# A change to a kernel

A Trainium2 kernel in raw Bass. Each change is traced through the code before it is run; then its result is given, and at the end why.

## The inputs

From the reference program:

~~~python
kernel_name = 'mk_adj_preln_d1_adj_r2_a637f5'
_drawn_inputs = setup_inputs
def setup_inputs(seed: int=0):
    np.random.seed(seed)
    _w = jnp.asarray
    def _rec_inputs():
        import jax
        import jax.numpy as jnp
        _gk = jax.random.key(seed)
        x = -0.0005207 + 1.001 * jax.random.normal(jax.random.fold_in(_gk, 1), (4096, 256), jnp.float32)
        _a = jax.random.bernoulli(jax.random.fold_in(_gk, 2), 0.00390625, (4096, 4096))
        _af = _a.astype(jnp.float32)
        adj = _af
        return (x, adj)
    x, adj = _rec_inputs()
    def _L0_gnn_setup():
        import jax, jax.numpy as jnp
        import numpy as np
        N = 2048
        INPUT_DIM = 256
        KEY_DIM = 64
        OUT_DIM = 256
        N_HEADS = 8
        IDENTITY_BIAS = 0.01
        MASK_VAL = 1e+16
        def _xavier(key, shape, gain=np.sqrt(2.0)):
            std = gain * np.sqrt(2.0 / (shape[-2] + shape[-1]))
            return jax.random.normal(key, shape, dtype=jnp.float32) * np.float32(std)
        key = jax.random.key(seed)
        kx, ka, kk, kq, kv, ko = jax.random.split(key, 6)
        node_matrix = jax.random.normal(kx, (N, INPUT_DIM), dtype=jnp.float32)
        adjacency_matrix = jax.random.bernoulli(ka, 0.01, (N, N)).astype(jnp.float32)
        Wks = _xavier(kk, (N_HEADS, INPUT_DIM, KEY_DIM))
        Wqs = _xavier(kq, (N_HEADS, INPUT_DIM, KEY_DIM))
        Wvs = _xavier(kv, (N_HEADS, INPUT_DIM, KEY_DIM))
        Wo = _xavier(ko, (N_HEADS, KEY_DIM, OUT_DIM))
        return {'node_matrix': node_matrix, 'adjacency_matrix': adjacency_matrix, 'Wks': Wks, 'Wqs': Wqs, 'Wvs': Wvs, 'Wo': Wo}
    _L0_gnn_all = _L0_gnn_setup()
    _L0_gnn_in = {k: v for k, v in _L0_gnn_all.items() if k in ('Wks', 'Wqs', 'Wvs', 'Wo')}
    del _L0_gnn_all
    return {'x': x, 'adj': adj, 'L0_gnn_Wks': _L0_gnn_in['Wks'], 'L0_gnn_Wqs': _L0_gnn_in['Wqs'], 'L0_gnn_Wvs': _L0_gnn_in['Wvs'], 'L0_gnn_Wo': _L0_gnn_in['Wo']}
def setup_inputs(seed=0):
    import zlib
    import numpy as np
    out = dict(_drawn_inputs(seed))
    spreads = {}
    factors = {}
    for name, (base, spread) in spreads.items():
        noise = np.random.default_rng([zlib.crc32(name.encode()), seed]).standard_normal(out[name].shape)
        drawn = base * np.exp(spread * noise) if base else spread * noise
        out[name] = jnp.asarray(drawn.astype(out[name].dtype))
    for name, factor in factors.items():
        out[name] = (out[name] * factor).astype(out[name].dtype)
    return out
~~~

## The kernel

This version passes the check below. Lines that stand in the diff are not repeated here, as marked.

~~~python
from contextlib import ExitStack
import concourse.bass as bass
from concourse import mybir
from concourse.alu_op_type import AluOpType as ALU
ACT = mybir.ActivationFunctionType
AX_X = mybir.AxisListType.X
F32 = mybir.dt.float32
F32R = mybir.dt.float32r
BF16 = mybir.dt.bfloat16
N, D, HEADS, KD = 4096, 256, 8, 64
P = 128
DC = D // P
GROUP = 4
GROUPS = HEADS // GROUP
QT = 2
QW = QT * P
PAIRS = N // QW
STEPS = PAIRS * GROUP
MT = N // P
SLOT = 1024
SPT = N // SLOT
SLOTS = QT * SPT
TS = MT // 2
# ... lines 24 to 29 stand in the diff
MASK_VAL = 1e16
LOWEST = -3.0e38
PLAN = [1, 2, 3, 4, 5, 6, 7, None]
QUERY_AT = 3
START = 1
def count(i, h, per, extra):
    return i * (GROUP * per) + (h * per + extra)
# ... lines 37 to 197 stand in the diff
                body(i, h, True, True)
        for h in range(GROUP):
            body(PAIRS - 1, h, h + 1 < GROUP, h + 2 < GROUP)
    with nc.Block() as block:
        @block.sync
        def _(sp):
            def load_hq(i):
                sp.dma_start(hq[:, :, :], hT[:, :, bass.ds(i * QW, QW)]).then_inc(hq_in, 16)
            def load_base(i):
                sp.dma_start(acc[:, :, :], base[bass.ds(i * QW, QW), :].rearrange("(a p) d -> p a d", p=P)).then_inc(base_in, 16)
# ... lines 208 to 214 stand in the diff
                sp.wait_ge(q_proj, count(i, 4, 1, 0))
                load_hq(i + 1)
                store(i)
                load_base(i + 1)
            store(PAIRS - 1)
# ... lines 220 to 245 stand in the diff
                pe.wait_ge(q_lo, count(i, h, 1, 0))
# ... lines 247 to 254 stand in the diff
                    pe.wait_ge(q_hi, count(i, h, 1, 1))
                    pe.wait_ge(q_lo, count(i, h, 1, 1))
                if not (first and j < 2):
                    pe.wait_ge(slot_masked, count(i, h, SLOTS, j - 1))
# ... lines 259 to 265 stand in the diff
                if s % 4 == 0:
                    pe.wait_ge(probs_ready, count(i, h, SLOTS, SPT + s // 4 + 1))
                pe.wait_ge(pt_dve if s % 2 else pt_act, count(i, h, TS // 2, s // 2 + START))
                for a in range(2):
                    for q in range(QT):
                        col = (2 * s + a) * P
                        last = nc.tensor.transpose(psT[s % 2][:, a * QW + q * P:a * QW + (q + 1) * P],
                                                   S[:, h % 2, q, col:col + P], ident[:, :])
                last.then_inc(transposed, 1)
            def values(i, h, s):
                pe.wait_ge(pt_dve if s % 2 else pt_act, count(i, h, TS // 2, s // 2 + 1 + START))
                if s == 0:
                    pe.wait_ge(o_ready, count(i, h, 1, START))
                for a in range(2):
                    last = nc.tensor.matmul(psO[a * KD:(a + 1) * KD, 0:QW], V[:, 2 * s + a, h * KD:(h + 1) * KD],
                                            PT[:, s % RING, a * QW:(a + 1) * QW], start=(s == 0), stop=(s == TS - 1))
                last.then_inc(pt_free, 1)
            def project(i, h, nxt2):
                pe.wait_ge(o_ready, count(i, h, 1, 1 + START))
                pe.wait_ge(head_added, count(i, h, 1, START))
                if nxt2:
                    pe.wait_ge(q_lo, count(i, h, 1, 3))
                for q in range(QT):
                    last = nc.tensor.matmul(psP[:, q * D:(q + 1) * D], O[:, q * P:(q + 1) * P], wo[:, h, :], start=True, stop=True)
                last.then_inc(projected, 1)
            def step(i, h, nxt, nxt2):
                i1, h1 = (i, h + 1) if h + 1 < GROUP else (i + 1, 0)
                i2, h2 = (i, h + 2) if h + 2 < GROUP else (i + 1, h + 2 - GROUP)
                for c, j in enumerate(PLAN):
                    if nxt and j is not None:
                        scores(i1, h1, j)
                    transposes(i, h, 2 * c)
                    if c:
                        values(i, h, 2 * c - 2)
# ... lines 300 to 325 stand in the diff
                part = S[:, h % 2, q, k * SLOT:(k + 1) * SLOT]
                nc.scalar.activation(part, part, ACT.Exp, bias=negm[:, h % 2, q:q + 1],
                                     accum_out=sums[:, h % 2, q, k:k + 1]).then_inc(probs_ready, 1)
            def step(i, h, nxt, nxt2):
                i1, h1 = (i, h + 1) if h + 1 < GROUP else (i + 1, 0)
                i2, h2 = (i, h + 2) if h + 2 < GROUP else (i + 1, h + 2 - GROUP)
                for c in range(TS // 2):
                    s = 2 * c
                    act.wait_ge(transposed, count(i, h, TS, s + 1))
                    act.wait_ge(pt_free, count(i, h, TS, s + 1))
                    nc.scalar.activation(PT[:, s % RING, :], psT[0][:, :], ACT.Copy).then_inc(pt_act, 1)
                    if c % 2 == 0 and c < 6:
# ... lines 338 to 344 stand in the diff
                    exps(i1, h1, 1, 0)
# ... lines 346 to 365 stand in the diff
                    dve.wait_ge(bias_ready, i * QT + (q + 1))
                wait_apart(dve, scores_ready, count(i, h, SLOTS, j + 1), dve_passed)
                part = S[:, h % 2, q, k * SLOT:(k + 1) * SLOT]
                nc.vector.tensor_tensor_reduce(out=part, in0=psS[j % 2][:, :], in1=B[:, q, k * SLOT:(k + 1) * SLOT],
                                               scale=SCALE, scalar=LOWEST, op0=ALU.add, op1=ALU.max,
                                               accum_out=mx[:, h % 2, q, k:k + 1]).then_inc(slot_masked, 1)
                if k == SPT - 1:
                    dve.wait_ge(slot_masked, count(i, h, SLOTS, j + 1))
                    own = S[:, h % 2, q, bass.ds(i * QW + q * P, P)]
                    nc.vector.tensor_tensor(own, own, diag[:, :], ALU.add)
                    nc.vector.tensor_reduce(negm[:, h % 2, q:q + 1], mx[:, h % 2, q, :], AX_X, ALU.max,
                                            negate=True).then_inc(row_ready, 1)
            def denominators(i, h):
                dve.wait_ge(probs_ready, count(i, h, SLOTS, SLOTS))
                nc.vector.tensor_reduce(den[:, :], sums[:, h % 2, :, :], AX_X, ALU.add).then_inc(summed, 1)
                dve.wait_ge(summed, count(i, h, 1, 1))
                nc.vector.reciprocal(rden[:, :], den[:, :]).then_inc(den_ready, 1)
            def add_head(i, h):
                dve.wait_ge(projected, count(i, h, 1, 1 + START))
                dve.wait_ge(den_ready, count(i, h, 1, 1))
                if h == 0:
                    dve.wait_ge(base_in, i * 16 + 16)
                else:
                    dve.wait_ge(head_added, count(i, h, 1, START))
                if h == GROUP - 1:
                    dve.wait_ge(stored, i * 16 + 16 * START)
                dst = res if h == GROUP - 1 else acc
                for q in range(QT):
                    last = nc.vector.scalar_tensor_tensor(out=dst[:, q, :], in0=psP[:, q * D:(q + 1) * D],
                                                          scalar=rden[:, q:q + 1], in1=acc[:, q, :],
                                                          op0=ALU.mult, op1=ALU.add)
                last.then_inc(head_added, 1)
            def step(i, h, nxt, nxt2):
                i1, h1 = (i, h + 1) if h + 1 < GROUP else (i + 1, 0)
                i2, h2 = (i, h + 2) if h + 2 < GROUP else (i + 1, h + 2 - GROUP)
                for c, j in enumerate(PLAN):
                    if nxt and j is not None:
                        mask(i1, h1, j)
                    s = 2 * c + 1
# ... lines 405 to 420 stand in the diff
            steps(dve, step)
def build(nc, x, adj, Wk, Wq, Wv, Wo, out):
    hT = nc.dram_tensor("hT_scratch", [P, DC, N], F32, kind="Internal").ap()
    partial = nc.dram_tensor("partial_scratch", [N, D], F32, kind="Internal").ap()
    with ExitStack() as ctx:
        def sb(name, shape, dt=F32):
            return ctx.enter_context(nc.sbuf_tensor(name, shape, dt))
        def sem(name):
            return ctx.enter_context(nc.semaphore(name))
        K2 = sb("K2", [P, GROUP, N], F32R)
        V = sb("V", [P, MT, GROUP * KD])
# ... lines 432 to 441 stand in the diff
        res = sb("res", [P, QT, D])
        ident = sb("ident", [P, P])
        notI = sb("notI", [P, P], BF16)
        diag = sb("diag", [P, P])
        mx = sb("mx", [P, 2, QT, SPT])
        negm = sb("negm", [P, 2, QT])
# ... lines 448 to 467 stand in the diff
            def _(pool):
                nc.gpsimd.memset(ident[:, :], 0.0).then_inc(ones_set, 1)
                nc.gpsimd.memset(notI[:, :], 1.0).then_inc(ones_set, 1)
                nc.gpsimd.memset(diag[:, :], 0.0).then_inc(ones_set, 1)
                pool.wait_ge(ones_set, 3)
                for m, fill in ((ident, 1.0), (notI, 0.0), (diag, IDENTITY_BIAS)):
# ... lines 474 to 485 stand in the diff
    from concourse.bass_utils import run_bass_kernel_spmd
    nc = bacc.Bacc("TRN2", target_bir_lowering=False, num_devices=1)
    arrays, args = {}, []
    for name, a in (("x", x), ("adj", adj), ("Wk", L0_gnn_Wks), ("Wq", L0_gnn_Wqs), ("Wv", L0_gnn_Wvs), ("Wo", L0_gnn_Wo)):
        a = np.ascontiguousarray(a)
        arrays[f"in_{name}"] = a
        args.append(nc.dram_tensor(f"in_{name}", a.shape, mybir.dt.from_np(a.dtype), kind="ExternalInput").ap())
    out = nc.dram_tensor("out", [N, D], F32, kind="ExternalOutput").ap()
    build(nc, *args, out)
    r = run_bass_kernel_spmd(nc, [arrays], core_ids=[0])
    return r.results[0]["out"]
~~~

## The check

Each version is built for the chip and then run in the instruction-level simulator with its race detector on. The run must end, and the outputs must be finite and agree with the reference within bounds. A version can fail by a data race, a semaphore race, a deadlock, NaN or inf, wrong values, a read of memory that it has not written, or a refusal by the build. The simulator fills memory that was never written with NaN and refuses most reads of bytes that still belong to an earlier tile.

## Change 1, to the kernel above

~~~diff
--- before.py
+++ after.py
@@ -24,6 +24,8 @@
 RING = 4
 BANK = 512
 CH = 512
+CR = CH // P
+NC = N // CH
 EPS = 1e-5
 SCALE = float(KD) ** -0.5
 IDENTITY_BIAS = 0.01
@@ -37,161 +39,38 @@
 def wait_apart(engine, sem, value, passed):
     engine.wait_ge(sem, value)
     engine.sem_inc(passed, 1)
-def blk_norm(nc, sem, x, hT, xb, stats, mv, rstd, half, hb, psT, ident):
-    NB = N // CH
-    R = CH // P
-    x_v = x.rearrange("(n r p) d -> n p r d", p=P, r=R)
-    x_in = [sem(f"x_in{b}") for b in range(2)]
-    h_out = [sem(f"h_out{b}") for b in range(2)]
-    consts, stat1, aggr, var_ready, rstd_ready = (sem(s) for s in ("n_consts", "n_stat1", "n_aggr", "n_var", "n_rstd"))
-    normed, x_transposed, h_ready, passed = sem("normed"), sem("x_transposed"), sem("h_ready"), sem("n_passed")
-    with nc.Block() as block:
-        @block.sync
-        def _(sp):
-            def load(n, b):
-                sp.dma_start(xb[b], x_v[bass.ds(n, 1), :, :, :].rearrange("a p r d -> p (a r) d")).then_inc(x_in[b], 16)
-            load(0, 0)
-            load(1, 1)
-            with sp.Fori(0, NB // 2 - 1) as i:
-                for b in range(2):
-                    sp.wait_ge(x_transposed, i * 2 + b + 1)
-                    load(i * 2 + (b + 2), b)
-        @block.gpsimd
-        def _(pool):
-            with pool.Fori(0, NB // 2) as i:
-                for b in range(2):
-                    pool.wait_ge(var_ready, i * 2 + (b + 1))
-                    nc.gpsimd.tensor_tensor(rstd[:, b, :], mv[:, b, :, 1], half[:, :], ALU.pow).then_inc(rstd_ready, 1)
-        @block.vector
-        def _(dve):
-            nc.vector.memset(half[:, :], -0.5).then_inc(consts, 1)
-            dve.wait_ge(consts, 1)
-            with dve.Fori(0, NB // 2) as i:
-                for b in range(2):
-                    dve.wait_ge(x_in[b], i * 16 + 16)
-                    for r in range(R):
-                        nc.vector.bn_stats(stats[:, b, r, :], xb[b][:, r, :]).then_inc(stat1, 1)
-                    for r in range(R):
-                        wait_apart(dve, stat1, i * (2 * R) + (b * R + r + 1), passed)
-                        nc.vector.bn_aggr(mv[:, b, r, :], stats[:, b, r, :]).then_inc(aggr, 1)
-                    dve.wait_ge(aggr, i * (2 * R) + (b * R + R))
-                    nc.vector.tensor_scalar(mv[:, b, :, 1], mv[:, b, :, 1], EPS, None, ALU.add).then_inc(var_ready, 1)
-                    dve.wait_ge(rstd_ready, i * 2 + (b + 1))
-                    for r in range(R):
-                        last = nc.vector.tensor_scalar(xb[b][:, r, :], xb[b][:, r, :], mv[:, b, r, 0:1],
-                                                       rstd[:, b, r:r + 1], ALU.subtract, ALU.mult)
-                    last.then_inc(normed, 1)
-        @block.tensor
-        def _(pe):
-            with pe.Fori(0, NB // 2) as i:
-                for b in range(2):
-                    pe.wait_ge(normed, i * 2 + (b + 1))
-                    pe.wait_ge(h_ready, i * 2 + (b + START))
-                    for c in range(DC):
-                        for r in range(R):
-                            last = nc.tensor.transpose(psT[c][:, r * P:(r + 1) * P], xb[b][:, r, c * P:(c + 1) * P],
-                                                       ident[:, :])
-                    last.then_inc(x_transposed, 1)
-        @block.scalar
-        def _(act):
-            def one(i, b):
-                act.wait_ge(x_transposed, i * 2 + (b + 1))
-                for c in range(DC):
-                    last = nc.scalar.activation(hb[b][:, c, :], psT[c][:, :], ACT.Relu)
-                last.then_inc(h_ready, 1)
-                act.wait_ge(h_ready, i * 2 + (b + 1 + START))
-                act.dma_start(hT[:, :, bass.ds((i * 2 + b) * CH, CH)], hb[b]).then_inc(h_out[b], 16)
-            act.sem_inc(h_ready, START)
-            one(0, 0)
-            one(0, 1)
-            with act.Fori(1, NB // 2) as i:
-                for b in range(2):
-                    act.wait_ge(h_out[b], i * 16)
-                    one(i, b)
-            for b in range(2):
-                act.wait_ge(h_out[b], 16 * (NB // 2))
-def blk_keys_values(nc, sem, g, hT, Wq, Wk, Wv, Wo, K2, V, hc, wk, wv, wq, wo, psK, psV):
-    NC = N // CH
+def blk_group(nc, sem, g, x, hT, adj, Wk, Wq, Wv, Wo, base, result, t):
+    (K2, V, S, B, PT, QH, QL, hq, wq, wo, O, acc, res, ident, notI, diag, mx, negm, sums, den, rden,
+     stats, mv, rstd, half, xb, hc, wk, wv, psS, psT, psO, psP) = t
+    norm = g == 0
     heads = slice(g * GROUP, (g + 1) * GROUP)
-    w_in = sem(f"w_in{g}")
+    x_v = x.rearrange("(n r p) d -> n p r d", p=P, r=CR)
+    psK = [[psS[pair][:, b * BANK:(b + 1) * BANK] for b in range(2)] for pair in range(GROUP // 2)]
+    psV = [psO, psP]
+    x_in = [sem(f"x_in{g}{b}") for b in range(2)]
     h_in = [sem(f"h_in{g}{b}") for b in range(2)]
-    k_proj, v_proj, k_hi, k_lo, v_act, v_dve = (sem(f"{s}{g}") for s in ("k_proj", "v_proj", "k_hi", "k_lo", "v_act", "v_dve"))
-    with nc.Block() as block:
-        @block.sync
-        def _(sp):
-            def load(n, b):
-                sp.dma_start(hc[b], hT[:, :, bass.ds(n * CH, CH)]).then_inc(h_in[b], 16)
-            load(0, 0)
-            load(1, 1)
-            with sp.Fori(0, NC // 2 - 1) as i:
-                for b in range(2):
-                    sp.wait_ge(v_proj, i * 4 + (2 * b + 2))
-                    load(i * 2 + (b + 2), b)
-        @block.scalar
-        def _(act):
-            for w, dst in ((Wk, wk), (Wq, wq)):
-                for c in range(DC):
-                    for copy in range(2):
-                        act.dma_start(dst[:, c, :, copy * KD:(copy + 1) * KD],
-                                      w[heads, c * P:(c + 1) * P, :].rearrange("h p k -> p h k")).then_inc(w_in, 16)
-            for c in range(DC):
-                act.dma_start(wv[:, c, :].rearrange("p (h k) -> p h k", k=KD),
-                              Wv[heads, c * P:(c + 1) * P, :].rearrange("h p k -> p h k")).then_inc(w_in, 16)
-            for copy in range(2):
-                act.dma_start(wo[copy * KD:(copy + 1) * KD, :, :], Wo[heads, :, :].rearrange("h k d -> k h d")).then_inc(w_in, 16)
-            act.sem_inc(v_act, START)
-            with act.Fori(0, NC // 2) as i:
-                for b in range(2):
-                    for h in range(GROUP):
-                        act.wait_ge(k_proj, i * (2 * GROUP) + (b * GROUP + h + 1))
-                        nc.scalar.activation(K2[:, h, bass.ds((i * 2 + b) * CH, CH)], psK[h], ACT.Copy).then_inc(k_hi, 1)
-                    act.wait_ge(v_proj, i * 4 + (2 * b + 1))
-                    nc.scalar.activation(V[:, bass.ds((i * 2 + b) * 4, 2), :], psV[0][:, :].rearrange("p (a n) -> p a n", a=2),
-                                         ACT.Copy).then_inc(v_act, 1)
-        @block.vector
-        def _(dve):
-            dve.sem_inc(k_lo, START)
-            dve.sem_inc(v_dve, START)
-            with dve.Fori(0, NC // 2) as i:
-                for b in range(2):
-                    for h in range(GROUP):
-                        dve.wait_ge(k_hi, i * (2 * GROUP) + (b * GROUP + h + 1))
-                        lo = K2[KD:2 * KD, h, bass.ds((i * 2 + b) * CH, CH)]
-                        hi = K2.bitcast(F32)[KD:2 * KD, h, bass.ds((i * 2 + b) * CH, CH)]
-                        nc.vector.tensor_tensor(lo, psK[h][KD:2 * KD, :], hi, ALU.subtract).then_inc(k_lo, 1)
-                    dve.wait_ge(v_proj, i * 4 + (2 * b + 2))
-                    nc.vector.tensor_copy(V[:, bass.ds((i * 2 + b) * 4 + 2, 2), :],
-                                          psV[1][:, :].rearrange("p (a n) -> p a n", a=2)).then_inc(v_dve, 1)
-        @block.tensor
-        def _(pe):
-            pe.wait_ge(w_in, 16 * (4 * DC + DC + 2))
-            with pe.Fori(0, NC // 2) as i:
-                for b in range(2):
-                    pe.wait_ge(h_in[b], i * 16 + 16)
-                    pe.wait_ge(k_lo, i * (2 * GROUP) + (b * GROUP + START))
-                    for h in range(GROUP):
-                        for c in range(DC):
-                            last = nc.tensor.matmul(psK[h], wk[:, c, h, :], hc[b][:, c, :], start=(c == 0), stop=(c == DC - 1))
-                        last.then_inc(k_proj, 1)
-                    for u, read in ((0, v_act), (1, v_dve)):
-                        pe.wait_ge(read, i * 2 + (b + START))
-                        for a in range(2):
-                            m = 2 * u + a
-                            for c in range(DC):
-                                last = nc.tensor.matmul(psV[u][:, a * 256:(a + 1) * 256], hc[b][:, c, m * P:(m + 1) * P],
-                                                        wv[:, c, :], start=(c == 0), stop=(c == DC - 1))
-                        last.then_inc(v_proj, 1)
-def blk_attention(nc, sem, g, hT, adj, base, result, K2, V, wq, wo, S, B, notI, diag, QH, QL, hq, PT, O, acc, res,
-                  mx, negm, sums, den, rden, psS, psT, psO, psP, ident):
+    h_out = [sem(f"h_out{g}{b}") for b in range(2)]
+    (w_in, wqo_in, half_set, stat1, aggr, var_ready, rstd_ready, normed, x_transposed, h_ready, k_proj, v_proj, k_hi, k_lo,
+     v_act, v_dve) = (sem(f"{s}{g}") for s in (
+         "w_in", "wqo_in", "half_set", "stat1", "aggr", "var_ready", "rstd_ready", "normed", "x_transposed", "h_ready",
+         "k_proj", "v_proj", "k_hi", "k_lo", "v_act", "v_dve"))
     hq_in, base_in, stored = sem(f"hq_in{g}"), sem(f"base_in{g}"), sem(f"stored{g}")
     dve_passed, pool_passed = sem(f"dve_passed{g}"), sem(f"pool_passed{g}")
-    adj_in = [sem(f"adj_in{g}{k}") for k in range(SPT)]
-    (bias_conv, bias_ready, q_proj, q_hi, q_lo, scores_ready, slot_masked, max_reduced, row_ready, probs_ready,
+    adj_in = [[sem(f"adj_in{g}{q}{k}") for k in range(SPT)] for q in range(QT)]
+    (bias_conv, bias_ready, q_proj, q_hi, q_lo, scores_ready, slot_masked, row_ready, probs_ready,
      transposed, pt_act, pt_dve, pt_free, o_ready, projected, summed, den_ready, head_added) = (
         sem(f"{s}{g}") for s in (
-            "bias_conv", "bias_ready", "q_proj", "q_hi", "q_lo", "scores_ready", "slot_masked", "max_reduced", "row_ready",
+            "bias_conv", "bias_ready", "q_proj", "q_hi", "q_lo", "scores_ready", "slot_masked", "row_ready",
             "probs_ready", "transposed", "pt_act", "pt_dve", "pt_free", "o_ready", "projected", "summed", "den_ready",
             "head_added"))
+    def chunks(engine, body):
+        with engine.Fori(0, NC // 2 - 1) as i:
+            for b in range(2):
+                body(i, b, True)
+        body(NC // 2 - 1, 0, True)
+        body(NC // 2 - 1, 1, False)
+    def after(i, b):
+        return (i, 1) if b == 0 else (i + 1, 0)
     def steps(engine, body):
         with engine.Fori(0, PAIRS - 1) as i:
             for h in range(GROUP):
@@ -208,7 +87,29 @@
             def store(i):
                 sp.wait_ge(head_added, count(i, 3, 1, 1 + START))
                 sp.dma_start(result[bass.ds(i * QW, QW), :].rearrange("(a p) d -> p a d", p=P), res[:, :, :]).then_inc(stored, 16)
+            def load_x(i, b):
+                sp.dma_start(xb[b], x_v[bass.ds(i * 2 + b, 1), :, :, :].rearrange("a p r d -> p (a r) d")).then_inc(x_in[b], 16)
+            def load_h(i, b):
+                sp.dma_start(hc[b], hT[:, :, bass.ds((i * 2 + b) * CH, CH)]).then_inc(h_in[b], 16)
+            load = load_x if norm else load_h
+            load(0, 0)
+            load(0, 1)
+            for c in range(DC):
+                sp.dma_start(wq[:, c, :].rearrange("p (h k) -> p h k", k=KD),
+                             Wq[heads, c * P:(c + 1) * P, :].rearrange("h p k -> p h k")).then_inc(wqo_in, 16)
+            for copy in range(2):
+                sp.dma_start(wo[copy * KD:(copy + 1) * KD, :, :], Wo[heads, :, :].rearrange("h k d -> k h d")).then_inc(wqo_in, 16)
+            with sp.Fori(0, NC // 2 - 1) as i:
+                for b in range(2):
+                    if norm:
+                        sp.wait_ge(x_transposed, i * 2 + b + 1)
+                    else:
+                        sp.wait_ge(v_proj, i * 4 + (2 * b + 2 + START))
+                    load(i + 1, b)
             sp.sem_inc(stored, 16 * START)
+            if norm:
+                for b in range(2):
+                    sp.wait_ge(h_out[b], 16 * (NC // 2 + START))
             load_hq(0)
             load_base(0)
             with sp.Fori(0, PAIRS - 1) as i:
@@ -220,26 +121,65 @@
             sp.wait_ge(stored, 16 * (PAIRS + START))
         @block.gpsimd
         def _(pool):
-            def fill(i, first):
+            def load_adj(i, q, first):
+                for k in range(SPT):
+                    if not first:
+                        pool.wait_ge(slot_masked, count(i, 0, SLOTS, q * SPT + k + 1 - SLOTS))
+                    rows = adj[bass.ds(i * QW + q * P, P), k * SLOT:(k + 1) * SLOT]
+                    pool.dma_start(B[:, q, k * SLOT:(k + 1) * SLOT], rows).then_inc(adj_in[q][k], 16)
+            def convert(i, q):
+                for k in range(SPT):
+                    wait_apart(pool, adj_in[q][k], i * 16 + 16, pool_passed)
+                    part = B[:, q, k * SLOT:(k + 1) * SLOT]
+                    last = nc.gpsimd.tensor_scalar(part, part, -1.0, MASK_VAL / SCALE, ALU.add, ALU.mult)
+                last.then_inc(bias_conv, 1)
+                pool.wait_ge(bias_conv, i * QT + q + 1)
+                own = B[:, q, bass.ds(i * QW + q * P, P)]
+                nc.gpsimd.tensor_tensor(own, own, notI[:, :], ALU.mult).then_inc(bias_ready, 1)
+            for q in range(QT):
+                load_adj(0, q, True)
+            if norm:
+                pool.wait_ge(half_set, 1)
+                with pool.Fori(0, NC // 2) as i:
+                    for b in range(2):
+                        pool.wait_ge(var_ready, i * 2 + (b + 1))
+                        nc.gpsimd.tensor_tensor(rstd[:, b, :], mv[:, b, :, 1], half[:, :], ALU.pow).then_inc(rstd_ready, 1)
+            for q in range(QT):
+                convert(0, q)
+            with pool.Fori(1, PAIRS) as i:
                 for q in range(QT):
-                    for k in range(SPT):
-                        if not first:
-                            pool.wait_ge(slot_masked, count(i, 0, SLOTS, 0) - (SLOTS - (q * SPT + k + 1)))
-                        rows = adj[bass.ds(i * QW + q * P, P), k * SLOT:(k + 1) * SLOT]
-                        pool.dma_start(B[:, q, k * SLOT:(k + 1) * SLOT], rows).then_inc(adj_in[k], 16)
-                    for k in range(SPT):
-                        wait_apart(pool, adj_in[k], i * (16 * QT) + 16 * (q + 1), pool_passed)
-                        part = B[:, q, k * SLOT:(k + 1) * SLOT]
-                        last = nc.gpsimd.tensor_scalar(part, part, -1.0, MASK_VAL / SCALE, ALU.add, ALU.mult)
-                    last.then_inc(bias_conv, 1)
-                    pool.wait_ge(bias_conv, i * QT + q + 1)
-                    own = B[:, q, bass.ds(i * QW + q * P, P)]
-                    nc.gpsimd.tensor_tensor(own, own, notI[:, :], ALU.mult).then_inc(bias_ready, 1)
-            fill(0, True)
-            with pool.Fori(1, PAIRS) as i:
-                fill(i, False)
+                    load_adj(i, q, False)
+                    convert(i, q)
         @block.tensor
         def _(pe):
+            def transpose_x(i, b):
+                pe.wait_ge(normed, i * 2 + (b + 1))
+                pe.wait_ge(h_ready, i * 2 + (b + START))
+                for c in range(DC):
+                    for r in range(CR):
+                        last = nc.tensor.transpose(psT[c][:, r * P:(r + 1) * P], xb[b][:, r, c * P:(c + 1) * P], ident[:, :])
+                last.then_inc(x_transposed, 1)
+            def keys_values(i, b, nxt):
+                if norm:
+                    pe.wait_ge(h_ready, i * 2 + (b + 1 + START))
+                else:
+                    pe.wait_ge(h_in[b], i * 16 + 16)
+                for pair in range(GROUP // 2):
+                    pe.wait_ge(k_lo, i * (2 * GROUP) + (b * GROUP + 2 * (pair + 1)))
+                    for c in range(DC):
+                        last = nc.tensor.matmul(psK[pair][b], wk[:, c, pair * P:(pair + 1) * P], hc[b][:, c, :],
+                                                start=(c == 0), stop=(c == DC - 1))
+                    last.then_inc(k_proj, 1)
+                if norm and nxt:
+                    transpose_x(*after(i, b))
+                for u, read in ((0, v_act), (1, v_dve)):
+                    pe.wait_ge(read, i * 2 + (b + START))
+                    for a in range(2):
+                        m = 2 * u + a
+                        for c in range(DC):
+                            last = nc.tensor.matmul(psV[u][:, a * 256:(a + 1) * 256], hc[b][:, c, m * P:(m + 1) * P],
+                                                    wv[:, c, :], start=(c == 0), stop=(c == DC - 1))
+                    last.then_inc(v_proj, 1)
             def query(i, h, wait_hq, first):
                 if wait_hq:
                     pe.wait_ge(hq_in, i * 16 + 16)
@@ -247,8 +187,9 @@
                 if not first:
                     pe.wait_ge(head_added, count(i, h, 1, START - 2))
                 for c in range(DC):
-                    last = nc.tensor.matmul(psP[:, 0:QW], wq[:, c, h, :], hq[:, c, :], start=(c == 0), stop=(c == DC - 1))
-                last.then_inc(q_proj, 1)
+                    last = nc.tensor.matmul(psP[:, 0:QW], wq[:, c, h * KD:(h + 2) * KD], hq[:, c, :],
+                                            start=(c == 0), stop=(c == DC - 1))
+                last.then_inc(q_proj, 2)
             def scores(i, h, j, first=False):
                 q, k = divmod(j, SPT)
                 if j == 0:
@@ -259,7 +200,7 @@
                 for part, hi in ((QH, True), (QL, False)):
                     for b in range(SLOT // BANK):
                         col = k * SLOT + b * BANK
-                        last = nc.tensor.matmul(psS[j % 2][:, b * BANK:(b + 1) * BANK], part[:, h % 2, q * P:(q + 1) * P],
+                        last = nc.tensor.matmul(psS[j % 2][:, b * BANK:(b + 1) * BANK], part[:, h, q * P:(q + 1) * P],
                                                 K2[:, h, col:col + BANK], start=hi, stop=not hi)
                 last.then_inc(scores_ready, 1)
             def transposes(i, h, s):
@@ -300,26 +241,57 @@
                     transposes(i, h, 2 * c + 1)
                     if c:
                         values(i, h, 2 * c - 1)
-                    if nxt2 and c == QUERY_AT:
+                    if nxt2 and h % 2 == 0 and c == QUERY_AT:
                         query(i2, h2, h2 == 0, False)
                 values(i, h, TS - 2)
                 values(i, h, TS - 1)
                 if nxt2:
                     scores(i2, h2, 0)
                 project(i, h, nxt2)
+            pe.sem_inc(v_proj, START)
+            pe.wait_ge(w_in, 16 * 2 * DC)
+            if norm:
+                transpose_x(0, 0)
+            chunks(pe, keys_values)
             pe.sem_inc(pt_free, RING)
             pe.sem_inc(projected, START)
+            pe.wait_ge(wqo_in, 16 * (DC + 2))
+            pe.wait_ge(k_lo, NC * GROUP + 2 * GROUP)
+            pe.wait_ge(v_act, NC + START)
+            pe.wait_ge(v_dve, NC + START)
             query(0, 0, True, True)
-            query(0, 1, False, True)
             for j in range(SLOTS):
                 scores(0, 0, j, True)
             scores(0, 1, 0)
             steps(pe, step)
         @block.scalar
         def _(act):
+            def relu(i, b):
+                act.wait_ge(x_transposed, i * 2 + (b + 1))
+                if not (isinstance(i, int) and i == b == 0):
+                    act.wait_ge(v_proj, i * 4 + (2 * b - 2 + START))
+                act.wait_ge(h_out[b], i * 16 + 16 * START)
+                for c in range(DC):
+                    last = nc.scalar.activation(hc[b][:, c, :], psT[c][:, :], ACT.Relu)
+                last.then_inc(h_ready, 1)
+                act.wait_ge(h_ready, i * 2 + (b + 1 + START))
+                act.dma_start(hT[:, :, bass.ds((i * 2 + b) * CH, CH)], hc[b]).then_inc(h_out[b], 16)
+            def keys_values(i, b, nxt):
+                for h in range(GROUP):
+                    if h == 2 and norm and nxt:
+                        relu(*after(i, b))
+                    act.wait_ge(k_proj, i * GROUP + (b * (GROUP // 2) + h // 2 + 1))
+                    rows = slice(h % 2 * KD, (h % 2 + 1) * KD)
+                    nc.scalar.activation(K2[0:KD, h, bass.ds((i * 2 + b) * CH, CH)], psK[h // 2][b][rows, :], ACT.Copy).then_inc(k_hi, 1)
+                act.wait_ge(v_proj, i * 4 + (2 * b + 1 + START))
+                nc.scalar.activation(V[:, bass.ds((i * 2 + b) * CR, 2), :], psV[0][:, :].rearrange("p (a n) -> p a n", a=2),
+                                     ACT.Copy).then_inc(v_act, 1)
             def query_hi(i, h):
-                act.wait_ge(q_proj, count(i, h, 1, 1))
-                nc.scalar.activation(QH[:, h % 2, :], psP[:, 0:QW], ACT.Copy).then_inc(q_hi, 1)
+                act.wait_ge(q_proj, count(i, h, 1, 2))
+                for e in range(2):
+                    for half_ in range(2):
+                        last = nc.scalar.activation(QH[half_ * KD:(half_ + 1) * KD, h + e, :], psP[e * KD:(e + 1) * KD, 0:QW], ACT.Copy)
+                last.then_inc(q_hi, 2)
             def exps(i, h, q, k):
                 if k == 0:
                     act.wait_ge(row_ready, count(i, h, QT, q + 1))
@@ -338,7 +310,7 @@
                         exps(i, h, 1, c // 2 + 1)
                     if nxt and c >= SPT:
                         exps(i1, h1, 0, c - SPT)
-                    if nxt2 and c == QUERY_AT:
+                    if nxt2 and h % 2 == 0 and c == QUERY_AT:
                         act.wait_ge(scores_ready, count(i, h, SLOTS, SLOTS))
                         query_hi(i2, h2)
                 if nxt:
@@ -346,20 +318,60 @@
                 act.wait_ge(pt_free, count(i, h, TS, TS + RING))
                 act.wait_ge(projected, count(i, h, 1, START))
                 nc.scalar.activation(O[:, :], psO[:, 0:QW], ACT.Copy).then_inc(o_ready, 1)
+            for w, dst in ((Wk, wk), (Wv, wv)):
+                for c in range(DC):
+                    act.dma_start(dst[:, c, :].rearrange("p (h k) -> p h k", k=KD),
+                                  w[heads, c * P:(c + 1) * P, :].rearrange("h p k -> p h k")).then_inc(w_in, 16)
+            act.sem_inc(v_act, START)
+            if norm:
+                act.sem_inc(h_ready, START)
+                for b in range(2):
+                    act.sem_inc(h_out[b], 16 * START)
+                relu(0, 0)
+            chunks(act, keys_values)
             act.sem_inc(pt_act, START)
             act.sem_inc(o_ready, START)
             query_hi(0, 0)
-            query_hi(0, 1)
             for k in range(SPT):
                 exps(0, 0, 0, k)
             exps(0, 0, 1, 0)
             steps(act, step)
         @block.vector
         def _(dve):
+            def normalise(i, b):
+                dve.wait_ge(x_in[b], i * 16 + 16)
+                for r in range(CR):
+                    nc.vector.bn_stats(stats[:, b, r, :], xb[b][:, r, :]).then_inc(stat1, 1)
+                wait_apart(dve, stat1, i * (2 * CR) + (b + 1) * CR, dve_passed)
+                for r in range(CR):
+                    nc.vector.bn_aggr(mv[:, b, r, :], stats[:, b, r, :]).then_inc(aggr, 1)
+                dve.wait_ge(aggr, i * (2 * CR) + (b + 1) * CR)
+                nc.vector.tensor_scalar(mv[:, b, :, 1], mv[:, b, :, 1], EPS, None, ALU.add).then_inc(var_ready, 1)
+                dve.wait_ge(rstd_ready, i * 2 + (b + 1))
+                for r in range(CR):
+                    last = nc.vector.tensor_scalar(xb[b][:, r, :], xb[b][:, r, :], mv[:, b, r, 0:1],
+                                                   rstd[:, b, r:r + 1], ALU.subtract, ALU.mult)
+                last.then_inc(normed, 1)
+            def keys_values(i, b, nxt):
+                if norm and nxt:
+                    normalise(*after(i, b))
+                for h in range(GROUP):
+                    dve.wait_ge(k_hi, i * (2 * GROUP) + (b * GROUP + h + 1))
+                    rows = slice(h % 2 * KD, (h % 2 + 1) * KD)
+                    cols = bass.ds((i * 2 + b) * CH, CH)
+                    nc.vector.tensor_tensor(K2[KD:2 * KD, h, cols], psK[h // 2][b][rows, :], K2.bitcast(F32)[0:KD, h, cols],
+                                            ALU.subtract).then_inc(k_lo, 1)
+                dve.wait_ge(v_proj, i * 4 + (2 * b + 2 + START))
+                nc.vector.tensor_copy(V[:, bass.ds((i * 2 + b) * CR + 2, 2), :],
+                                      psV[1][:, :].rearrange("p (a n) -> p a n", a=2)).then_inc(v_dve, 1)
             def query_lo(i, h):
-                dve.wait_ge(q_hi, count(i, h, 1, 1))
-                nc.vector.tensor_tensor(QL[:, h % 2, :], psP[:, 0:QW], QH.bitcast(F32)[:, h % 2, :],
-                                        ALU.subtract).then_inc(q_lo, 1)
+                dve.wait_ge(q_hi, count(i, h, 1, 2))
+                for e in range(2):
+                    for half_ in range(2):
+                        rows = slice(half_ * KD, (half_ + 1) * KD)
+                        last = nc.vector.tensor_tensor(QL[rows, h + e, :], psP[e * KD:(e + 1) * KD, 0:QW],
+                                                       QH.bitcast(F32)[rows, h + e, :], ALU.subtract)
+                last.then_inc(q_lo, 2)
             def mask(i, h, j):
                 q, k = divmod(j, SPT)
                 if h == 0 and k == 0:
@@ -405,16 +417,24 @@
                     dve.wait_ge(transposed, count(i, h, TS, s + 1))
                     dve.wait_ge(pt_free, count(i, h, TS, s + 1))
                     nc.vector.tensor_copy(PT[:, s % RING, :], psT[1][:, :]).then_inc(pt_dve, 1)
-                    if nxt2 and c == QUERY_AT:
+                    if nxt2 and h % 2 == 0 and c == QUERY_AT:
                         query_lo(i2, h2)
                 denominators(i, h)
                 if nxt2:
                     mask(i2, h2, 0)
                 add_head(i, h)
+            dve.sem_inc(k_lo, 2 * GROUP)
+            dve.sem_inc(v_dve, START)
+            if norm:
+                nc.vector.memset(half[:, :], -0.5).then_inc(half_set, 1)
+                normalise(0, 0)
+            chunks(dve, keys_values)
             dve.sem_inc(pt_dve, START)
             dve.sem_inc(head_added, START)
+            if norm:
+                for b in range(2):
+                    dve.wait_ge(h_out[b], 16 * (NC // 2 + START))
             query_lo(0, 0)
-            query_lo(0, 1)
             for j in range(SLOTS):
                 mask(0, 0, j)
             mask(0, 1, 0)
@@ -432,10 +452,10 @@
         S = sb("S", [P, 2, QT, N])
         B = sb("B", [P, QT, N], BF16)
         PT = sb("PT", [P, RING, 2 * QW])
-        QH = sb("QH", [P, 2, QW], F32R)
-        QL = sb("QL", [P, 2, QW], F32R)
+        QH = sb("QH", [P, GROUP, QW], F32R)
+        QL = sb("QL", [P, GROUP, QW], F32R)
         hq = sb("hq", [P, DC, QW])
-        wq = sb("wq", [P, DC, GROUP, 2 * KD])
+        wq = sb("wq", [P, DC, GROUP * KD])
         wo = sb("wo", [P, GROUP, D])
         O = sb("O", [P, QW])
         acc = sb("acc", [P, QT, D])
@@ -448,20 +468,18 @@
         sums = sb("sums", [P, 2, QT, SPT])
         den = sb("den", [P, QT])
         rden = sb("rden", [P, QT])
-        stats = sb("stats", [P, 2, CH // P, 6])
-        mv = sb("mv", [P, 2, CH // P, 2])
-        rstd = sb("rstd", [P, 2, CH // P])
-        half = sb("half", [P, CH // P])
+        stats = sb("stats", [P, 2, CR, 6])
+        mv = sb("mv", [P, 2, CR, 2])
+        rstd = sb("rstd", [P, 2, CR])
+        half = sb("half", [P, CR])
         psS = [ctx.enter_context(nc.psum_tensor(f"psS{j}", [P, SLOT], F32)) for j in range(2)]
         psT = [ctx.enter_context(nc.psum_tensor(f"psT{j}", [P, BANK], F32)) for j in range(2)]
         psO = ctx.enter_context(nc.psum_tensor("psO", [P, BANK], F32))
         psP = ctx.enter_context(nc.psum_tensor("psP", [P, BANK], F32))
         xb = [S[:, 0, 0, b * 1024:(b + 1) * 1024].rearrange("p (r d) -> p r d", d=D) for b in range(2)]
-        hb = [S[:, 0, 1, b * 1024:(b + 1) * 1024].rearrange("p (c n) -> p c n", c=DC) for b in range(2)]
         hc = [S[:, 1, 0, b * 1024:(b + 1) * 1024].rearrange("p (c n) -> p c n", c=DC) for b in range(2)]
-        wk = S[:, 1, 1, 0:1024].rearrange("p (c h k) -> p c h k", c=DC, h=GROUP)
-        wv = S[:, 1, 1, 1024:1536].rearrange("p (c n) -> p c n", c=DC)
-        psK = [psS[h // 2][:, (h % 2) * BANK:(h % 2 + 1) * BANK] for h in range(GROUP)]
+        wk = S[:, 1, 1, 0:512].rearrange("p (c n) -> p c n", c=DC)
+        wv = S[:, 1, 1, 512:1024].rearrange("p (c n) -> p c n", c=DC)
         ones_set, consts = sem("ones_set"), sem("consts")
         with nc.Block() as block:
             @block.gpsimd
@@ -474,12 +492,11 @@
                     nc.gpsimd.affine_select(out=m[:, :], in_=m[:, :], compare_op=ALU.not_equal, fill=fill, base=0,
                                             pattern=[[-1, P]], channel_multiplier=1).then_inc(consts, 1)
                 pool.wait_ge(consts, 3)
-        blk_norm(nc, sem, x, hT, xb, stats, mv, rstd, half, hb, psT, ident)
+        tiles = (K2, V, S, B, PT, QH, QL, hq, wq, wo, O, acc, res, ident, notI, diag, mx, negm, sums, den, rden,
+                 stats, mv, rstd, half, xb, hc, wk, wv, psS, psT, psO, psP)
         for g in range(GROUPS):
-            blk_keys_values(nc, sem, g, hT, Wq, Wk, Wv, Wo, K2, V, hc, wk, wv, wq, wo, psK, psT)
-            blk_attention(nc, sem, g, hT, adj, x if g == 0 else partial, out if g == GROUPS - 1 else partial,
-                          K2, V, wq, wo, S, B, notI, diag, QH, QL, hq, PT, O, acc, res,
-                          mx, negm, sums, den, rden, psS, psT, psO, psP, ident)
+            blk_group(nc, sem, g, x, hT, adj, Wk, Wq, Wv, Wo, x if g == 0 else partial,
+                      out if g == GROUPS - 1 else partial, tiles)
 def kernel(x, adj, L0_gnn_Wks, L0_gnn_Wqs, L0_gnn_Wvs, L0_gnn_Wo):
     import concourse.bacc as bacc
     import numpy as np
~~~

### Trace

1. The hunks in the diff's order.
- Constants: `CR = 4`, `NC = 8`.
- `blk_norm`, `blk_keys_values` and `blk_attention` merge into `blk_group`. New semaphores appear, `adj_in` becomes per (q, k), `max_reduced` goes, `psK[pair][b]` lies over psS, and psV becomes psO and psP.
- SP: x/h chunk loads, wq/wo loads, `h_out` waits.
- Pool: both q of adj are loaded first, then the pow loop, then `convert`.
- PE: `transpose_x`, `keys_values`, and a two-head `query` with increment 2. QH/QL are indexed by h.
- ACT: `relu`, `keys_values`, a four-copy `query_hi`, Wk/Wv loads.
- DVE: `normalise`, `keys_values`, a four-op `query_lo`, `h_out` waits.
- Allocation: QH and QL grow to 4 heads, wq shrinks, hb goes, and wk/wv are views of S.

2. Does space still hold? Per partition: K2 65536, V 32768, S 65536, B 16384, PT 8192, QH 4096, QL 4096, hq 2048, wq 2048, wo 4096, O 1024, acc 2048, res 2048, ident 512, notI 256, diag 512. That makes 211200. The small tiles add 464, giving 211664. The limit is about 208 KiB, so about 1.1 KB stays free. PSUM is 4 + 2 + 1 + 1 = 8 banks. Semaphores are 53 per group, 106 plus two constants, under the 256 on the core, of which some are reserved.

3. First chunk with g = 0. SP loads chunks 0 and 1 into xb. DVE sets `half` (`half_set` 1) and runs `normalise(0, 0)`: four bn_stats take `stat1` to 4, the wait is `0 + 1*4`, four aggr follow, wait 4, then `var_ready` 1. Pool waits `half_set` 1 and `var_ready` 1, and gives `rstd_ready` 1. DVE then gives `normed` 1. Each bn_aggr reads only stats completed before the shared wait. PE waits `w_in` 64 (four DMAs of 16), `normed` 1 and `h_ready` 1 (initial), and transposes. ACT's `relu(0, 0)` waits `x_transposed` 1 and `h_out[0]` 16 (initial), and takes `h_ready` to 2. PE `keys_values(0, 0)` asks for 0+0+1+1 = 2. The chain starts.

4. Is there a cycle once the next chunk is interleaved? PE for chunk 0 does pair 0, pair 1, `transpose_x(0,1)` (`normed` 2, `h_ready` 2), then V. DVE begins `keys_values(0,0)` with `normalise(0,1)`, which needs only the x load and Pool. ACT copies heads 0 and 1, then `relu(0,1)` waits `x_transposed` 2, which PE reaches without heads 2 and 3 being read, and `v_proj` ≥ 1, the initial value. V waits `v_act` 1, initial. Chunk 2's relu, called within chunk 1, asks `v_proj` ≥ 4-2+1 = 3. PE makes that with chunk 0's V, before chunk 1. Its `h_out[0]` ≥ 32 is the first store. PE's chunk 2 transpose asks `normed` 3, given at the head of DVE's chunk 1. No edge points backwards.

5. psK reuse: `k_lo` starts at 8. Chunk 2 pair 0 waits 8+0+2 = 10, the two subtractions of chunk 0 pair 0. Chunk 7 pair 1 waits 24+4+4 = 32, which is chunk 5 complete through head 3 (8+20+4 = 32). Each DVE subtraction follows ACT's copy by `k_hi`, so both readers are covered.

6. Can ACT and DVE collide in a bank? After head 0's `k_hi`, DVE reads `psK[0][b][0:64]` while ACT reads `psK[0][b][64:128]` for head 1. This is one bank, but quadrants 0-1 against 2-3. The Trainium skill's PSUM page says collisions are per bank × 32-partition quadrant and that different quadrants ran clean. DVE head 1 waits its own `k_hi`, and ACT by then has gone to `psK[1]`. The overlap is legal, though it is the narrowest spot in the change.

7. Are the shifted partitions legal? `K2[KD:2*KD]` takes PSUM rows 0 or 64 and SBUF rows 0:64. Only one tensor input is in SBUF and one in PSUM. The VectorE page's refusal and hang rules concern two SBUF inputs with different starts, and a PSUM input beside one SBUF input is neither. The ACT copies have one input. Starts are 0 or 64, 64 rows long. No operand breaks a stated rule.

8. Do the values agree? K2 holds hi in rows 0:64 and lo in 64:128. wq columns `h*KD:(h+2)*KD` put head h in psP rows 0:64 and head h+1 in 64:128. `query_hi` copies each into both halves of `QH[:, h+e]`, and `query_lo` subtracts the same rows. The score is (qhi+qlo)·(khi+klo), as before. V columns stay (h k), matching `wv`.

9. Query counts. Step h = 0 makes heads 2 and 3 with `q_proj`, `q_hi`, `q_lo` reaching 4i+4; step h = 2 makes heads 0 and 1 of i+1, reaching 4i+6. `project` waits 4i+h+3: values 3, 4, 5, 6 are covered by 4, 4, 6, 6. At h = 0 the value beforehand is 4i+2, so 4i+3 does wait for the new pair. `scores(i+1, 1, 0)` at h = 3 needs 4i+6, present. The last pair asks 60+1+3 = 64, reached by query(15, 2). `head_added` at i*4+h2+START-2 frees psP of the previous head. SP's `q_proj` 4i+4 means every reader of hq is finished.

10. May QH be overwritten early? Step (i,0) writes slots 2 and 3, last read by scores of (i-1,2) and (i-1,3). ACT waits all scores of (i,0), issued later on PE, whose matmuls complete in order. Step (i,2) writes 0 and 1 likewise. DVE's old reads of QH are covered by PE's `q_lo` wait before the new query.

11. hc and xb reuse. SP reloads xb at `x_transposed` 2i+b+1, the chunk in that buffer; for g = 1 it reloads hc at `v_proj` 4i+2b+3, which is 1+2(n+1). relu overwrites `hc[b]` after `v_proj` 2n-1 and `h_out[b]` 16i+16, so both PE and the store are past chunk n-2. rstd and mv slots recur two chunks later, mv after `rstd_ready` and DVE's own `stat1` wait, rstd after Pool's `var_ready` wait.

12. Handover to attention. PE waits `k_lo` 8*4+8 = 40 = 8+32, and `v_act`, `v_dve` 9. So psS, psO and psP are free and K2, V full. psT's last relu is covered by `h_ready` 9 in the last chunk. `wqo_in` 64 equals four DMAs. `mask(0, 1, 0)` overwrites `hc[0]`, which the hT store may still read; DVE waits both `h_out` at 80 = 16+64 first. wk/wv bytes are overwritten only after a `scores_ready` later than PE's use. SP waits the same 80 before `load_hq(0)`, so hT is in DRAM.

13. Pool: each of eight `adj_in[q][k]` has one DMA in flight, wait 16i+16. The reload wait is 32i+4q+k-7, the head 3 mask of the previous pair, unchanged. For i = 0 the loads need nothing, and DVE's normalisation does not wait for `convert`.

14. Removed names: hb and `max_reduced` have no printed user left. The printed mask uses `slot_masked` alone.

15. No fault was found. The riskiest new access is DVE's write of S over hc while the hT store reads it, closed by `dve.wait_ge(h_out[b], 16 * (NC // 2 + START))`. Next is the shared psK bank, closed by the quadrant split. The forecast is that the version passes; the remaining doubt is builder strictness over shifted partitions and a simulator that treats banks more coarsely.

Verdict before the run: it passes the check (chance of passing: 84 in 100).

### Result

The version passed the check.

## Why change 1 passed

A near version failed with a semaphore race:

~~~text
SemaphoreRace: Pool (I-187) waits for semaphore $129 adj_in00 >= 16, which can be met by Pool (I-160) (incremented it to 16) and also by Pool (I-164) (incremented it to 32): on hardware the wait may pass after either.
~~~

From that version to this one:

~~~diff
--- before.py
+++ after.py
@@ -57,5 +57,5 @@
     hq_in, base_in, stored = sem(f"hq_in{g}"), sem(f"base_in{g}"), sem(f"stored{g}")
     dve_passed, pool_passed = sem(f"dve_passed{g}"), sem(f"pool_passed{g}")
-    adj_in = [sem(f"adj_in{g}{k}") for k in range(SPT)]
+    adj_in = [[sem(f"adj_in{g}{q}{k}") for k in range(SPT)] for q in range(QT)]
     (bias_conv, bias_ready, q_proj, q_hi, q_lo, scores_ready, slot_masked, row_ready, probs_ready,
      transposed, pt_act, pt_dve, pt_free, o_ready, projected, summed, den_ready, head_added) = (
@@ -127,8 +127,8 @@
                         pool.wait_ge(slot_masked, count(i, 0, SLOTS, q * SPT + k + 1 - SLOTS))
                     rows = adj[bass.ds(i * QW + q * P, P), k * SLOT:(k + 1) * SLOT]
-                    pool.dma_start(B[:, q, k * SLOT:(k + 1) * SLOT], rows).then_inc(adj_in[k], 16)
+                    pool.dma_start(B[:, q, k * SLOT:(k + 1) * SLOT], rows).then_inc(adj_in[q][k], 16)
             def convert(i, q):
                 for k in range(SPT):
-                    wait_apart(pool, adj_in[k], i * (16 * QT) + 16 * (q + 1), pool_passed)
+                    wait_apart(pool, adj_in[q][k], i * 16 + 16, pool_passed)
                     part = B[:, q, k * SLOT:(k + 1) * SLOT]
                     last = nc.gpsimd.tensor_scalar(part, part, -1.0, MASK_VAL / SCALE, ALU.add, ALU.mult)
@@ -269,5 +269,6 @@
             def relu(i, b):
                 act.wait_ge(x_transposed, i * 2 + (b + 1))
-                act.wait_ge(v_proj, i * 4 + (2 * b - 2 + START) if b or not isinstance(i, int) or i else START)
+                if not (isinstance(i, int) and i == b == 0):
+                    act.wait_ge(v_proj, i * 4 + (2 * b - 2 + START))
                 act.wait_ge(h_out[b], i * 16 + 16 * START)
                 for c in range(DC):
@@ -468,8 +469,8 @@
         den = sb("den", [P, QT])
         rden = sb("rden", [P, QT])
-        stats = sb("stats", [P, 2, CH // P, 6])
-        mv = sb("mv", [P, 2, CH // P, 2])
-        rstd = sb("rstd", [P, 2, CH // P])
-        half = sb("half", [P, CH // P])
+        stats = sb("stats", [P, 2, CR, 6])
+        mv = sb("mv", [P, 2, CR, 2])
+        rstd = sb("rstd", [P, 2, CR])
+        half = sb("half", [P, CR])
         psS = [ctx.enter_context(nc.psum_tensor(f"psS{j}", [P, SLOT], F32)) for j in range(2)]
         psT = [ctx.enter_context(nc.psum_tensor(f"psT{j}", [P, BANK], F32)) for j in range(2)]
~~~

The easiest place to break is Pool's new order: `load_adj(0, q, True)` runs for both q before any `convert`, so two DMAs per column block k are in flight. `adj_in = [[sem(f"adj_in{g}{q}{k}") ...` gives each its own semaphore, and `convert` waits `i * 16 + 16` on it. In the loop over pairs, the next DMA on the same `adj_in[q][k]` is issued only after the earlier one was waited for.

The near version had `adj_in[k]` for both rows. Its first wait, >= 16, could be met by I-160 or by I-164. Their instruction numbers are four apart, SPT is 4, and `adj_in00` in that version is g = 0, k = 0, so they are the k = 0 loads of q = 0 and q = 1. The message follows from the checker's rule: I-164's increment, which the wait does not count, is ordered neither after the wait nor after I-160's. The DMA skill page gives the chip's: completion is not FIFO, and two DMAs in flight on one semaphore can fill each other's count, so `convert` could read part of B before it lands. That harm is not run.

The kernel before the change also shared `adj_in[k]`, but its `fill` waited for and converted q = 0 before issuing q = 1's loads. The other hunks of the near diff, relu's skipped wait and the `CR` shapes, do not touch this race.

The trace in hindsight. The forecast was right. Step 13 decided it: eight `adj_in[q][k]`, one DMA in flight on each, wait 16i+16. Step 15 ranked the write over hc and the shared psK bank as riskiest and left this place out of its ranking. Recounted and found to hold: 211664 bytes, 53 semaphores per group, the `k_lo` waits 10, 32 and 40, `h_out` 80, the `q_lo` waits 4i+h+3 and the reload wait 32i+4q+k-7. The pass settles that the build takes the shifted partitions and that the checker accepts ACT and DVE in different quadrants of one bank; the chip's behaviour is not run.

To carry over. When DMA loads are hoisted so that several are in flight before the first wait, check that each in-flight DMA that is waited for separately has its own semaphore (one wait for the total of all may share one); an order of waits that made a shared one safe disappears with the hoist.
